# A change to a kernel

A Trainium2 kernel in raw Bass for eight cores. Each change is traced through the code before it is run; then its result is given, and at the end why.

## The inputs

From the reference program:

~~~python
kernel_name = 'mk_adj_ffn_d1_adj_r2_69e2d6'
~~~

The reference program's inputs, by name, type and shape, before any split over the cores:

~~~text
x: float32 [8, 1024, 256]
adj: int32 [8, 1024, 1024]
L0_gnn_attn_w: float32 [3, 512]
L0_gnn_attn_b: float32 [3]
L0_gnn_W1: float32 [3, 256, 1024]
L0_gnn_b1: float32 [3, 1024]
L0_gnn_W2: float32 [3, 1024, 256]
L0_gnn_b2: float32 [3, 256]
L0_gnn_g1: float32 [3, 256]
L0_gnn_beta1: float32 [3, 256]
L0_gnn_g2: float32 [3, 256]
L0_gnn_beta2: float32 [3, 256]
L0_ffn_ln_g: float32 [256]
L0_ffn_ln_b: float32 [256]
L0_ffn_attn_w: float32 [256, 256]
L0_ffn_attn_b: float32 [256]
L0_ffn_gate_w: float32 [8, 256]
L0_ffn_fc1_w: float32 [8, 1024, 256]
L0_ffn_fc1_b: float32 [8, 1024]
L0_ffn_fc2_w: float32 [8, 256, 1024]
L0_ffn_fc2_b: float32 [8, 256]
L0_ffn_next_w: float32 [256, 256]
L0_ffn_next_b: float32 [256]
~~~

## The kernel

This version passes the check below. Parts that the changes do not touch are left out, as marked.

~~~python
from contextlib import ExitStack
import concourse.bass as bass
from concourse import mybir
P = 128
F32 = mybir.dt.float32
BF16 = mybir.dt.bfloat16
F16 = mybir.dt.float16
I32 = mybir.dt.int32
ALU = mybir.AluOpType
ACT = mybir.ActivationFunctionType
CORES = 8
EPS = 1e-5
SLOPE = 0.2
NOT_NBR = 2.0 ** 100
LEAST = -(2.0 ** 120)
W_SCALE, IN_SCALE = 2.0 ** 8, 2.0 ** 4
def adj_ffn_kernel(nc, x, adj, attn_rows, attn_b, w1, w2, bias1, b2_rows, rows, norm_cols, ffn_cols, out_cols,
                   attn_w, next_w, eye, out):
    N, D = x.shape
    NT = N // P
    L = attn_rows.shape[0]
    KD = D // P
    STAGES = w1.shape[0]
    HID = w1.shape[2]
    KH = HID // P
    UR = 4
    U = UR * P
    HALVES = NT // UR
    GNN = L * HALVES
    W_SLOTS = 3
    HID_BUFS = 3
    W_CHUNK, W_BUFS = 1024, 4
    W1_CHUNKS = KD * HID // W_CHUNK
    CHUNKS = 2 * W1_CHUNKS
    assert HALVES == 2 and STAGES == L + HALVES and N == NT * P
    with ExitStack() as ctx:
        def sb(name, shape, dt=F32):
            return ctx.enter_context(nc.sbuf_tensor(name, shape, dt))
        def sem(name):
            return ctx.enter_context(nc.semaphore(name))
        X = sb("X", [P, NT, D + 1])
# ... lines 42 to 51 left out
        row_s = sb("row_s", [P, L, 4, D])
        attn_row = sb("attn_row", [P, L, 2, D])
# ... lines 54 to 56 left out
        ident = sb("ident", [P, P])
# ... lines 58 to 63 left out
        attn_bias = sb("attn_bias", [P, L])
# ... lines 65 to 75 left out
        G = sb("G", [P, NT])
        H = sb("H", [P, NT])
# ... lines 78 to 83 left out
        NORMS = 4
        stats = sb("stats", [P, NORMS, NT, 6])
        mv = sb("mv", [P, NORMS, NT, 2])
        var_e = sb("var_e", [P, NORMS, NT])
        rstd = sb("rstd", [P, NORMS, NT])
        shift = sb("shift", [P, NORMS, NT])
        neg_half = sb("neg_half", [P, NT])
        eps_row = sb("eps_row", [P, NT])
        act_tick = sb("act_tick", [P, 1])
        far_col = sb("far_col", [P, 1])
        prob_words = prob[:, :, :, :].rearrange("p a t u -> p (a t u)")
        adj_in = prob_words.bitcast(I32).rearrange("p (t n) -> p t n", t=NT)
        hid = prob_words[:, 0:KH * U].bitcast(F16).rearrange("p (k i u) -> p k i u", k=KH, i=2)
        late = prob_words[:, NT * U:2 * NT * U].rearrange("p (s d u) -> p s d u", d=KD, u=U)
        xfT, nT, x1T = late[:, 0], late[:, 1], late[:, 2:4]
        nbr_words = nbr[:, :, :].rearrange("p t n -> p (t n)").bitcast(F32).rearrange("p (s t d) -> p s t d", s=2, d=D)
# ... lines 100 to 104 left out
        agg = [ctx.enter_context(nc.psum_tensor(f"agg{i}", [P, 512], F32)) for i in range(UR)]
        ff = [ctx.enter_context(nc.psum_tensor(f"ff{i}", [P, 512], F32)) for i in range(2)]
        work = [ctx.enter_context(nc.psum_tensor(f"work{i}", [P, 512], F32)) for i in range(2)]
# ... lines 108 to 112 left out
        sum_bank = (agg, (ff[0], ff[1], agg[0], agg[1]))
        def nbr_bank(it):
            return (agg[0], agg[1], agg[3], agg[0])[it] if it < UR else work[0]
        x_loaded = [sem(f"x_loaded{i}") for i in range(HALVES)]
        adj_loaded = [sem(f"adj_loaded{i}") for i in range(NT)]
        attn_in = sem("attn_in")
        attn_row_in = sem("attn_row_in")
        rows_in = sem("rows_in")
        consts_in = sem("consts_in")
        chunk_in = [sem(f"chunk_in{i}") for i in range(W_BUFS)]
        xin_loaded = sem("xin_loaded")
        stored = sem("stored")
        ident_ready = sem("ident_ready")
        norm_consts = sem("norm_consts")
        ones_set = sem("ones_set")
        far_set = sem("far_set")
        cols_scaled = sem("cols_scaled")
        b2_added = sem("b2_added")
        nbr_made = sem("nbr_made")
        nbr_ready = sem("nbr_ready")
# ... lines 133 to 137 left out
        START = NORMS
        xn_ready = [sem(f"xn_ready{i}") for i in range(HALVES)]
        s_ready = sem("s_ready")
        s_done = sem("s_done")
        s_copied = sem("s_copied")
        cols_ready = sem("cols_ready")
        guard_ready = sem("guard_ready")
# ... lines 145 to 186 left out
        table_loaded = sem("table_loaded")
# ... lines 188 to 191 left out
        def splits(l):
            return ((0, CHUNKS + W1_CHUNKS), (CHUNKS + W1_CHUNKS, 3 * CHUNKS), (3 * CHUNKS, 4 * CHUNKS),
                    (4 * CHUNKS, STAGES * CHUNKS))[l]
        DVE_MASKS = [((0,) if l == 0 else (UR,), (2, 4, 7) if l == 0 else (3,))[half] for l in range(L) for half in range(HALVES)]
        def masks_before(u, t, by_dve):
            by = lambda v, n: sum((i in DVE_MASKS[v]) == by_dve for i in range(n))
            return sum(by(v, NT) for v in range(u)) + by(u, t + 1)
        OUT_COLS = (((0, U),), ((0, U // 2), (U // 2, U)))
        y_bank = (ff, work)
        next_bank = ((agg[2], agg[3]), (agg[0], agg[1]))
        def rows_of(tensor, t0, n):
            return tensor[t0 * P:(t0 + n) * P, :].rearrange("(t p) d -> p t d", p=P)
        @block.sync
        def _(sp):
            def load_chunk(c):
                s, i = divmod(c, CHUNKS)
                if c >= W_BUFS:
                    sp.wait_ge(w_split, c - W_BUFS + 1)
                if i < W1_CHUNKS:
                    k = W_CHUNK // HID
                    src = w1[s].rearrange("(k p) n -> p k n", p=P)[:, i * k:(i + 1) * k]
                else:
                    k = W_CHUNK // D
                    src = w2[s].rearrange("(k p) n -> p k n", p=P)[:, (i - W1_CHUNKS) * k:(i - W1_CHUNKS + 1) * k]
                sp.dma_start(chunk[:, c % W_BUFS].rearrange("p (k n) -> p k n", k=k), src).then_inc(chunk_in[c % W_BUFS], 16)
            sp.dma_start(X[:, 0:UR, 0:D], rows_of(x, 0, UR)).then_inc(x_loaded[0], 16)
            sp.dma_start(attn_row[:, 0:1], attn_rows[0:1].partition_broadcast(P)).then_inc(attn_row_in, 16)
            sp.dma_start(X[:, UR:NT, 0:D], rows_of(x, UR, UR)).then_inc(x_loaded[1], 16)
            sp.dma_start(ident[:], eye).then_inc(attn_in, 16)
            sp.dma_start(attn_bias[:], attn_b.partition_broadcast(P)).then_inc(attn_in, 16)
            for t in range(NT):
                sp.dma_start(adj_in[:, (t + UR) % NT], adj[t * P:(t + 1) * P, :]).then_inc(adj_loaded[t], 16)
            for dst, src in ((h[:, 0:L], b2_rows.partition_broadcast(P)), (row_s[:], rows.partition_broadcast(P))):
                sp.dma_start(dst, src).then_inc(rows_in, 16)
            for c in range(CHUNKS):
                load_chunk(c)
            for dst, src in ((bias1s[:], bias1), (norm_col[:], norm_cols), (ffn_col[:], ffn_cols), (out_col[:], out_cols),
                             (attn_row[:, 1:L], attn_rows[1:L].partition_broadcast(P)),
                             (attn_ws[:], attn_w.rearrange("(k p) n -> p k n", p=P)),
                             (next_ws[:], next_w.rearrange("(k p) n -> p k n", p=P))):
                sp.dma_start(dst, src).then_inc(consts_in, 16)
            for c in range(CHUNKS, (STAGES - 1) * CHUNKS):
                load_chunk(c)
            sp.wait_ge(guard_ready, GNN)
            sp.dma_start(x_in, rows_of(x, 0, NT)).then_inc(xin_loaded, 16)
            for c in range((STAGES - 1) * CHUNKS, STAGES * CHUNKS):
                load_chunk(c)
            for f in range(HALVES):
                for i, (a, b) in enumerate(OUT_COLS[f]):
                    for n in range(KD):
                        sp.wait_ge(out_ready, (f + i) * KD + n + 1)
                        sp.dma_start(out[n, :, f * U + a:f * U + b], oT[:, f, n, a:b]).then_inc(stored, 16)
            sp.wait_ge(stored, (1 + HALVES) * KD * 16)
        @block.gpsimd
        def _(pool):
            steps = [0]
            def step(ins):
                steps[0] += 1
                ins.then_inc(pool_step, 1)
                pool.wait_ge(pool_step, steps[0])
            def power(kind, a, b, count):
                which = kind % NORMS
                pool.wait_ge(var_ready[kind], count)
                step(pool.tensor_tensor(var_e[:, which, a:b], mv[:, which, a:b, 1], eps_row[:, a:b], ALU.add))
                pool.tensor_tensor(rstd[:, which, a:b], var_e[:, which, a:b], neg_half[:, a:b], ALU.pow)\
                    .then_inc(rstd_ready[kind], 1)
            def own_edge(it):
                pool.wait_ge(nbr_made, it + 1)
                own = nbr[:, it, it * P:(it + 1) * P]
                pool.tensor_tensor(own, own, off_diag[:], ALU.mult).then_inc(nbr_ready, 1)
            def mask(u, t):
                l, half = divmod(u, HALVES)
                if t in DVE_MASKS[u]:
                    return
                if l == 0:
                    pool.wait_ge(nbrt_ready, (half + 1) * UR)
                pool.wait_ge(t_ready, u * NT + t + 1)
                pool.tensor_tensor(prob[:, 1 - half, t], prob[:, 1 - half, t], nbr_t[:, t, half * U:(half + 1) * U], ALU.subtract)\
                    .then_inc(masked, 1)
            def add_b2(u, r):
                l, half = divmod(u, HALVES)
                t = half * UR + r
                pool.wait_ge(turn_done, (u + 1) * KD)
                step(pool.tensor_tensor(h[:, t], h[:, t], row_s[:, l, 0], ALU.mult))
                pool.tensor_tensor(h[:, t], h[:, t], row_s[:, l, 1], ALU.add).then_inc(eb_ready, 1)
            def affine(u, r):
                l, half = divmod(u, HALVES)
                t = half * UR + r
                pool.wait_ge(z_ready, u * UR + r + 1)
                step(pool.tensor_tensor(X[:, t, 0:D], h[:, t], row_s[:, l, 2], ALU.mult))
                pool.tensor_tensor(X[:, t, 0:D], X[:, t, 0:D], row_s[:, l, 3] if l < L - 1 else x_in[:, t], ALU.add)\
                    .then_inc(x_ready, 1)
            pool.memset(neg_half[:], -0.5).then_inc(norm_consts, 1)
            pool.memset(eps_row[:], EPS).then_inc(norm_consts, 1)
            pool.wait_ge(norm_consts, 2)
            power(START, 0, UR, 1)
            pool.wait_ge(attn_in, 2 * 16)
            pool.tensor_copy(ident16[:], ident[:]).then_inc(ident_ready, 1)
            step(pool.tensor_scalar(off_diag[:], ident[:], -1.0, 1.0, ALU.mult, ALU.add))
            power(START, UR, NT, 2)
            for it in range(UR):
                own_edge(it)
            pool.wait_ge(cols_ready, 1)
            for t in range(UR):
                pool.tensor_scalar(X[:, t, 0:D], X[:, t, 0:D], mv[:, 0, t, 0:1], rstd[:, 0, t:t + 1], ALU.subtract, ALU.mult)\
                    .then_inc(xn_ready[0], 1)
            for it in range(UR, UR + 2):
                own_edge(it)
            pool.wait_ge(rows_in, 2 * 16)
            for i in range(L):
                ins = pool.tensor_tensor(row_s[:, i, 1], row_s[:, i, 1], h[:, i], ALU.add)
            ins.then_inc(b2_added, 1)
            own_edge(UR + 2)
            for l in range(L):
                A, B = HALVES * l, HALVES * l + 1
                for t in range(UR if l else 0, NT):
                    mask(A, t)
                    if l == 0 and t == 1:
                        own_edge(UR + 3)
                for t in range(NT):
                    mask(B, t)
                for r in range(UR):
                    power(0, r, r + 1, A * UR + r + 1)
                for r in range(UR):
                    power(0, UR + r, UR + r + 1, B * UR + r + 1)
                    if l == L - 1 and r % 2:
                        pool.wait_ge(xin_loaded, 16)
                        for t in range(UR + 2) if r == 1 else range(UR + 2, NT):
                            step(pool.tensor_tensor(x_in[:, t], x_in[:, t], row_s[:, l, 3], ALU.add))
                if l == 0:
                    pool.wait_ge(b2_added, 1)
                for r in range(UR):
                    add_b2(A, r)
# ... lines 325 to 353 left out
        def _(dve):
# ... lines 355 to 357 left out
            def step(ins):
                steps[0] += 1
                ins.then_inc(dve_step, 1)
                return steps[0]
            def need(n):
                dve.wait_ge(dve_step, n)
            def reduce(in0, in1, op0, op1, start, accum):
                junks[0] += 1
                slot = junks[0] % 2
                if junk_steps[slot]:
                    need(junk_steps[slot])
                n = in0.shape[-1]
                junk_steps[slot] = step(dve.tensor_tensor_reduce(junk[:, slot, 0:n], in0, in1, 1.0, start, op0, op1, accum))
                return junk_steps[slot]
            def ask_rstd(kind, t, src, done=True):
                which = kind % NORMS
                need(step(dve.bn_stats(stats[:, which, t], src)))
                ins = dve.bn_aggr(mv[:, which, t], stats[:, which, t])
                if done:
                    ins.then_inc(var_ready[kind], 1)
            def make_shift(kind, a, b):
                which = kind % NORMS
                dve.scalar_tensor_tensor(shift[:, which, a:b], mv[:, which, a:b, 0], -1.0, rstd[:, which, a:b], ALU.mult, ALU.mult)\
                    .then_inc(shift_ready[kind], 1)
            def normalise(t):
                dve.tensor_scalar(X[:, t, 0:D], X[:, t, 0:D], mv[:, 0, t, 0:1], rstd[:, 0, t:t + 1], ALU.subtract, ALU.mult)\
                    .then_inc(xn_ready[1], 1)
            def columns(l, half):
                a, b = half * UR, (half + 1) * UR
                dve.wait_ge(s_ready, l * NT + b)
                step(dve.tensor_scalar(s8[:, a:b], s_ij[:, a:b, 1], 1.0 - SLOPE, None, ALU.mult))
                step(dve.tensor_scalar(s2[:, a:b], s_ij[:, a:b, 1], SLOPE, None, ALU.mult))
                dve.tensor_scalar(c8[:, a:b], s_ij[:, a:b, 0], attn_bias[:, l:l + 1], 1.0 - SLOPE, ALU.add, ALU.mult)\
                    .then_inc(cols_ready, 1)
            def row_max(l, half, it):
                if l == 0:
                    dve.wait_ge(nbr_ready, it + 1)
                copied = it in LATE_ROWS[l] and (l == 0 or half == 0)
                if copied:
                    dve.wait_ge(s_copied, l + HALVES if l else half + 1)
                dve.wait_ge(s_done, l * HALVES + half + 1)
                s_row = first_s[:, half] if copied else s_bank[half][:, 0:U]
                if half:
                    need(first_max[it])
                n = reduce(s_row, nbr[:, it, half * U:(half + 1) * U], ALU.subtract, ALU.max,
                           u_half[:, 0, it:it + 1] if half else LEAST, u_half[:, half, it:it + 1])
                if not half:
                    first_max[it] = n
            first_max = [0] * NT
            LATE_ROWS = (range(UR, NT), range(UR + 2, NT), range(UR + 2, NT))
            def make_guard(a, b, um, g, h, done):
                c = c8[:, a:b]
                need(steps[0])
                step(dve.scalar_tensor_tensor(g_part[:, a:b], um, -SLOPE, c, ALU.mult, ALU.add))
                need(step(dve.scalar_tensor_tensor(h_part[:, a:b], um, -1.0, c, ALU.mult, ALU.subtract)))
                step(dve.scalar_tensor_tensor(g, um, -1.0, g_part[:, a:b], ALU.mult, ALU.min))
                dve.scalar_tensor_tensor(h, um, -SLOPE, h_part[:, a:b], ALU.mult, ALU.min).then_inc(done, 1)
            def guard(u):
                a, b = u % HALVES * UR, (u % HALVES + 1) * UR
                dve.wait_ge(cols_ready, u + 1)
                make_guard(a, b, u_half[:, 1, a:b], G[:, a:b], H[:, a:b], guard_ready)
                if u >= HALVES and u % HALVES == 0:
                    need(steps[0])
                    dve.tensor_tensor(G_drop[:], G[:, a:b], near_G[:], ALU.subtract).then_inc(drop_ready, 1)
            def guard_near(l):
                dve.wait_ge(cols_ready, l * HALVES + 1)
                make_guard(0, UR, u_half[:, 0, 0:UR], near_G[:], near_H[:], near_guard)
            def scores(u, t):
                l, half = divmod(u, HALVES)
                bank = g_bank[half]
                if l and half == 0 and t < UR:
                    bank = near_g_bank
                    if t == 0:
                        dve.wait_ge(near_bcast, l)
                        dve.wait_ge(near_h_copied, l)
                        dve.wait_ge(cols_ready, l * HALVES + 1)
                elif t == (UR if l and half == 0 else 0):
                    dve.wait_ge(bcast_done, u + 1)
                    dve.wait_ge(h_copied, u + 1)
                    dve.wait_ge(cols_ready, (l + 1) * HALVES if u else 1)
                if u == 0 and t == UR:
                    dve.wait_ge(cols_ready, HALVES)
                dve.scalar_tensor_tensor(prob[:, 1 - half, t], bank[:, 0:U], s8[:, t:t + 1], H_row[:, half], ALU.add, ALU.max)\
                    .then_inc(t_ready, 1)
                if t in DVE_MASKS[u]:
                    if u < HALVES:
                        dve.wait_ge(nbrt_ready, (half + 1) * UR)
                    dve.wait_ge(t_ready, u * NT + t + 1)
                    dve.tensor_tensor(prob[:, 1 - half, t], prob[:, 1 - half, t], nbr_t[:, t, half * U:(half + 1) * U], ALU.subtract)\
                        .then_inc(dve_masked, 1)
            def first_sums(u, rows):
# ... lines 449 to 458 left out
                if u == 0:
                    dve.wait_ge(b2_added, 1)
                sums = [near_sum[:, r] if near else sum_bank[half][r] for r in range(UR)]
                tile = [half * UR + r for r in range(UR)]
# ... lines 463 to 466 left out
                for r in rows:
                    need(done[r])
                    dve.scalar_tensor_tensor(h[:, tile[r]], sums[r][:, 0:D], rden[:, tile[r]:tile[r] + 1], X[:, tile[r], 0:D],
                                             ALU.mult, ALU.add).then_inc(agg_moved, 1)
                for r in rows:
                    dve.wait_ge(agg_moved, u * UR + r + 1)
# ... lines 473 to 476 left out
            def first_shift(u, r):
                dve.wait_ge(rstd_ready[0], u * UR + r + 1)
                t = u % HALVES * UR + r
                make_shift(0, t, t + 1)
            def turned_low(u, d):
                l, half = divmod(u, HALVES)
                dve.wait_ge(hT_high, u * KD + d + 1)
                n = step(dve.scalar_tensor_tensor(hT_rest[:, d], turn_bank[d][:, 0:U], norm_col[:, l, 0, d:d + 1],
                                                  inT[:, half, 0, d], ALU.mult, ALU.subtract))
                need(n)
                dve.tensor_scalar(inT[:, half, 1, d], hT_rest[:, d], norm_col[:, l, 1, d:d + 1], None, ALU.add)\
                    .then_inc(hT_low, 1)
            def hidden_low(u, k):
                dve.wait_ge(hid_high, u * KH + k + 1)
                dve.tensor_tensor(hid[:, k, 1], hid32[:, (u * KH + k) % HID_BUFS], hid[:, k, 0], ALU.subtract).then_inc(hid_low, 1)
            def split_low(c):
                s, i = divmod(c, CHUNKS)
                w, i = divmod(i, W1_CHUNKS)
                a, b = i * W_CHUNK, (i + 1) * W_CHUNK
                high, low = [(w1s, w2s)[w][:, s % W_SLOTS, j].rearrange("p k n -> p (k n)")[:, a:b] for j in range(2)]
                dve.wait_ge(w_high, c + 1)
                dve.scalar_tensor_tensor(low, chunk[:, c % W_BUFS], W_SCALE, high, ALU.mult, ALU.subtract).then_inc(w_split, 1)
            def second_sum(u, r):
                l, half = divmod(u, HALVES)
                t = half * UR + r
                n = u * UR + r + 1
                dve.wait_ge(sums_done, n)
                dve.wait_ge(eb_ready, n)
                dve.scalar_tensor_tensor(h[:, t], ff[r % 2][:, 0:D], 1.0 / W_SCALE, h[:, t], ALU.mult, ALU.add)\
                    .then_inc(ff_moved, 1)
# ... lines 507 to 519 left out
            def second_shift(u, r):
                l, half = divmod(u, HALVES)
                t = half * UR + r
                if l + 1 < L:
                    need(steps[0])
                dve.wait_ge(rstd_ready[1], u * UR + r + 1)
                if l + 1 < L:
                    dve.tensor_scalar(s_ij[:, t], s_mid[:, t], rstd[:, 1, t:t + 1], None, ALU.mult).then_inc(s_ready, 1)
                make_shift(1, t, t + 1)
            def front_stats(f, r):
                dve.wait_ge(x_ready, (GNN - HALVES + f) * UR + r + 1)
                ask_rstd(2, f * UR + r, X[:, f * UR + r, 0:D])
            def front_first(f, r):
                t = f * UR + r
                dve.wait_ge(rstd_ready[2], t + 1)
                dve.tensor_scalar(h[:, t], X[:, t, 0:D], mv[:, 2, t, 0:1], rstd[:, 2, t:t + 1], ALU.subtract, ALU.mult)\
                    .then_inc(n1_ready, 1)
                dve.wait_ge(n1_ready, t + 1)
                ask_rstd(3, t, h[:, t])
            def front_shift(f, r):
                t = f * UR + r
                dve.wait_ge(rstd_ready[3], t + 1)
                make_shift(3, t, t + 1)
            def front_second(f, r):
                t = f * UR + r
                dve.wait_ge(rstd_ready[3], t + 1)
                dve.tensor_scalar(z2[:, t], h[:, t], mv[:, 3, t, 0:1], rstd[:, 3, t:t + 1], ALU.subtract, ALU.mult)\
                    .then_inc(front_ready, 1)
            def attention_out(f):
                for d in range(KD):
                    dve.wait_ge(attn_done, f * KD + d + 1)
                    dve.wait_ge(front_moved, f * 3 * KD + d + 1)
                    n = step(dve.scalar_tensor_tensor(xfT[:, d], work[d][:, 0:U], ffn_col[:, 2, d:d + 1], xfT[:, d],
                                                      ALU.add, ALU.add))
                    need(n)
                    need(step(dve.tensor_scalar(inT[:, f, 0, d], xfT[:, d], IN_SCALE, None, ALU.mult)))
                    dve.scalar_tensor_tensor(inT[:, f, 1, d], xfT[:, d], IN_SCALE, inT[:, f, 0, d], ALU.mult, ALU.subtract)\
                        .then_inc(xa_split, 1)
            def output(f):
                dve.wait_ge(front_moved, (f + 1) * 3 * KD)
                for i, (a, b) in enumerate(OUT_COLS[f]):
                    for n in range(KD):
                        dve.wait_ge(o_gelu, (f + i) * KD + n + 1)
                        dve.tensor_tensor(oT[:, f, n, a:b], oT[:, f, n, a:b], x1T[:, f, n, a:b], ALU.add).then_inc(out_ready, 1)
            def score_rows(part):
                if part == 0:
# ... lines 566 to 570 left out
                if part == 1:
                    for i in range(1, L):
                        for w in range(2):
                            step(dve.tensor_tensor(attn_row[:, i, w], attn_row[:, i, w], row_s[:, i - 1, 2], ALU.mult))
                if part == 2:
                    need(steps[0])
                    step(dve.tensor_reduce(neg_sum[:, 1:L], attn_row[:, 1:L], mybir.AxisListType.X, ALU.add))
                if part == 3:
                    need(steps[0])
                    step(dve.tensor_tensor(attn_bias[:, 1:L], attn_bias[:, 1:L], k_dot[:, 1:L, 1], ALU.add))
                    need(step(dve.tensor_scalar(neg_sum[:, 1:L], neg_sum[:, 1:L], -1.0, None, ALU.mult)))
            def start_dots(w, a, b):
                for t in range(a, b):
                    reduce(X[:, t, 0:D], attn_row[:, 0, w], ALU.mult, ALU.add, 0.0, s_raw[:, t, w:w + 1])
            def start_scores(w, a, b):
                need(steps[0])
                need(step(dve.scalar_tensor_tensor(s_mid[:, a:b, w], mv[:, 0, a:b, 0], neg_sum[:, 0, w:w + 1], s_raw[:, a:b, w],
                                                   ALU.mult, ALU.subtract)))
                dve.wait_ge(rstd_ready[START], HALVES)
                return dve.scalar_tensor_tensor(s_ij[:, a:b, w], s_mid[:, a:b, w], -1.0, rstd[:, 0, a:b], ALU.mult, ALU.mult)
            dve.memset(X[:, :, D:D + 1], 1.0).then_inc(ones_set, 1)
            dve.memset(far_col[:], NOT_NBR).then_inc(far_set, 1)
            for half in range(HALVES):
                tiles = range(half * UR, (half + 1) * UR)
                dve.wait_ge(x_loaded[half], 16)
                for t in tiles:
                    step(dve.bn_stats(stats[:, 0, t], X[:, t, 0:D]))
                need(steps[0])
                for t in tiles:
                    ins = dve.bn_aggr(mv[:, 0, t], stats[:, 0, t])
                ins.then_inc(var_ready[START], 1)
                if half == 0:
                    dve.wait_ge(attn_row_in, 16)
                    step(dve.tensor_reduce(neg_sum[:, 0:1], attn_row[:, 0:1], mybir.AxisListType.X, ALU.add))
                start_dots(1, half * UR, (half + 1) * UR)
            start_scores(1, 0, NT).then_inc(s_ready, NT)
            start_dots(0, 0, UR)
            need(step(start_scores(0, 0, UR)))
            dve.wait_ge(attn_in, 2 * 16)
            columns(0, 0)
            for l in range(L):
                A, B = HALVES * l, HALVES * l + 1
                chunks = iter(range(*splits(l)))
                if l == 0:
                    for it in range(0, UR, 2):
                        for half in range(HALVES):
                            row_max(l, half, it)
                            row_max(l, half, it + 1)
                    guard(A)
                    start_dots(0, UR, NT)
                    scores(A, 0)
                    need(step(start_scores(0, UR, NT)))
                    columns(0, 1)
                    for t in range(1, NT):
                        scores(A, t)
                        if t <= UR:
                            normalise(UR + t - 1)
                            for it in (UR + (t - 1) // 2 * 2, UR + (t - 1) // 2 * 2 + 1):
                                row_max(l, (t - 1) % 2, it)
                        if t == UR:
                            guard(B)
                else:
                    late = LATE_ROWS[l]
                    for it in range(UR):
                        row_max(l, 1, it)
                    guard(A)
                    scores(A, UR - 1)
                    row_max(l, 1, UR)
                    scores(A, UR)
                    row_max(l, 1, UR + 1)
                    scores(A, UR + 1)
                    for it in late:
                        row_max(l, 0, it)
                        if it == late[0]:
                            scores(A, UR + 2)
                        row_max(l, 1, it)
                    guard(B)
                    scores(A, UR + 3)
# ... lines 649 to 751 left out
        @block.scalar
        def _(act):
            tables = [0]
            def table(function):
                if tables[0]:
                    act.wait_ge(table_loaded, tables[0])
                act.activation(act_tick[:], ident[:, 0:1], function).then_inc(table_loaded, 1)
                tables[0] += 1
            def normalise(kind, count, dst, src, t, done):
                which = kind % NORMS
                act.wait_ge(shift_ready[kind], count)
                act.activation(dst, src, ACT.Identity, scale=rstd[:, which, t:t + 1], bias=shift[:, which, t:t + 1])\
                    .then_inc(done, 1)
            def neighbours(it):
                act.wait_ge(adj_loaded[it], 16)
                act.activation(nbr[:, it], adj_in[:, (it + UR) % NT], ACT.Relu, scale=-NOT_NBR, bias=far_col[:, 0:1]).then_inc(nbr_made, 1)
            def neighbours_turned(it):
                act.wait_ge(nbrt_done, it + 1)
                src = nbr_bank(it)[:, :].bitcast(BF16).rearrange("p (t n) -> p t n", n=P)
                act.activation(nbr_t[:, :, it * P:(it + 1) * P], src, ACT.Copy).then_inc(nbrt_ready, 1)
            def copy_s(l, half):
                if l == 0:
                    act.wait_ge(guard_ready, 1)
                else:
                    act.wait_ge(ff_moved, (l * HALVES - 1) * UR + 1)
                act.activation(first_s[:, half], s_bank[half][:, 0:U], ACT.Copy).then_inc(s_copied, 1)
            def copy_h(u):
                act.wait_ge(h_bcast, u + 1)
                if u >= HALVES and u % HALVES == 0:
                    act.wait_ge(t_ready, u * NT + UR)
                act.activation(H_row[:, u % HALVES], h_bank[:, 0:U], ACT.Copy).then_inc(h_copied, 1)
            def copy_near_h(l):
                act.wait_ge(near_h_bcast, l)
                act.activation(H_row[:, 0], near_h_bank[:, 0:U], ACT.Copy).then_inc(near_h_copied, 1)
            def make_factor(l):
                act.wait_ge(drop_ready, l)
                act.activation(factor[:], G_drop[:], ACT.Exp).then_inc(factor_ready, 1)
            def move_near(l, r):
                act.wait_ge(near_agg_done, (l - 1) * UR + r + 1)
                act.activation(near_sum[:, r], agg[r][:, 0:D + 1], ACT.Copy).then_inc(near_moved, 1)
            def exps(u, t):
                by_dve = t in DVE_MASKS[u]
                act.wait_ge(dve_masked if by_dve else masked, masks_before(u, t, by_dve))
                act.activation(prob[:, 1 - u % HALVES, t], prob[:, 1 - u % HALVES, t], ACT.Exp, bias=s2[:, t:t + 1])\
                    .then_inc(probs_ready, 1)
            def first_norm(u, r):
                t = u % HALVES * UR + r
                normalise(0, u * UR + r + 1, h[:, t], h[:, t], t, h_ready)
            def second_norm(u, r):
                t = u % HALVES * UR + r
                normalise(1, u * UR + r + 1, h[:, t], h[:, t], t, z_ready)
            def turned(u):
                l, half = divmod(u, HALVES)
                for d in range(KD):
                    act.wait_ge(turn_done, u * KD + d + 1)
                    act.activation(inT[:, half, 0, d], turn_bank[d][:, 0:U], ACT.Identity,
                                   scale=norm_col[:, l, 0, d:d + 1], bias=norm_col[:, l, 1, d:d + 1]).then_inc(hT_high, 1)
            def gelu(u, k):
                n = u * KH + k
                stage = u // HALVES if u < GNN else L + u - GNN
                act.wait_ge(hid_done, n + 1)
                if n >= HID_BUFS:
                    act.wait_ge(hid_low, n - HID_BUFS + 1)
                act.activation(hid32[:, n % HID_BUFS], work[k % 2][:, 0:U], ACT.Gelu, bias=bias1s[:, stage, k:k + 1],
                               scale=1.0 / (W_SCALE * IN_SCALE)).then_inc(gelu_done, 1)
            def hidden_high(u, k):
                n = u * KH + k
                act.wait_ge(gelu_done, n + 1)
                act.activation(hid[:, k, 0], hid32[:, n % HID_BUFS], ACT.Copy).then_inc(hid_high, 1)
            def hidden(u, k):
                if k == KH - 1:
                    hidden_high(u, k - 1)
                gelu(u, k)
                if 0 < k < KH - 1:
                    hidden_high(u, k - 1)
                if k == KH - 1:
                    hidden_high(u, k)
            def split_high(c):
                s, i = divmod(c, CHUNKS)
                w, i = divmod(i, W1_CHUNKS)
                high = (w1s, w2s)[w][:, s % W_SLOTS, 0].rearrange("p k n -> p (k n)")[:, i * W_CHUNK:(i + 1) * W_CHUNK]
                act.wait_ge(chunk_in[c % W_BUFS], (c // W_BUFS + 1) * 16)
                act.activation(high, chunk[:, c % W_BUFS], ACT.Copy, scale=W_SCALE).then_inc(w_high, 1)
            def front_second(f, r):
                t = f * UR + r
                normalise(3, t + 1, z2[:, t], h[:, t], t, front_ready)
            def front_moves(f, a, b):
                for i in range(a, b):
                    which, d = divmod(i, KD)
                    act.wait_ge(front_done, f * 3 * KD + i + 1)
                    if which == 0:
                        act.activation(xfT[:, d], agg[d][:, 0:U], ACT.Copy).then_inc(front_moved, 1)
                    elif which == 1:
                        act.activation(nT[:, d], agg[2 + d][:, 0:U], ACT.Identity, scale=ffn_col[:, 0, d:d + 1],
                                       bias=ffn_col[:, 1, d:d + 1]).then_inc(front_moved, 1)
                    else:
                        act.activation(x1T[:, f, d], agg[d][:, 0:U], ACT.Copy).then_inc(front_moved, 1)
            def expert_out(f, d, i=0):
                a, b = OUT_COLS[f][i]
                act.wait_ge(sums_done, GNN * UR + (f + i) * KD + d + 1)
                act.activation(yT[:, d, a:b], y_bank[i][d][:, 0:b - a], ACT.Identity, scale=1.0 / W_SCALE, bias=out_col[:, f, d:d + 1])\
                    .then_inc(yT_ready, 1)
            def last_gelu(f, i=0):
                a, b = OUT_COLS[f][i]
                for n in range(KD):
                    act.wait_ge(next_done, (f + i) * KD + n + 1)
                    act.activation(oT[:, f, n, a:b], next_bank[i][n][:, 0:b - a], ACT.Gelu, bias=out_col[:, HALVES, n:n + 1])\
                        .then_inc(o_gelu, 1)
            act.wait_ge(attn_in, 2 * 16)
            table(ACT.Exp)
            act.wait_ge(far_set, 1)
            for it in range(UR):
                neighbours(it)
            for it in range(UR):
                neighbours_turned(it)
            for it in range(2):
                neighbours(UR + it)
            for half in range(HALVES):
                copy_s(0, half)
            for l in range(L):
                A, B = HALVES * l, HALVES * l + 1
                chunks = iter(range(*splits(l)))
                if l:
                    make_factor(l)
                copy_h(A)
# ... lines 877 to 880 left out
                for t in range(UR if l else 0, NT):
                    exps(A, t)
                    if l and t == UR:
                        for r in range(UR):
                            move_near(l, r)
                    if l and UR < t:
                        split_high(next(chunks))
                    if t == (UR, NT - 2, NT - 2)[l]:
                        copy_h(B)
                    if l == 0 and t < 2:
                        neighbours(UR + 2 + t)
                    if l == 0 and t < UR - 1:
                        neighbours_turned(UR + 1 + t)
                for t in range(NT):
                    exps(B, t)
                    if l == 0 and t % 2:
                        split_high(next(chunks))
# ... lines 898 to 964 left out
        def _(pe):
            def turn_neighbours(it):
                pe.wait_ge(nbr_ready, it + 1)
                if it == UR - 1 or it > UR:
                    pe.wait_ge(nbrt_ready, it if it > UR else 1)
                bank = nbr_bank(it)[:, :].bitcast(BF16)
                for t in range(NT):
                    ins = pe.transpose(bank[:, t * P:(t + 1) * P], nbr[:, it, t * P:(t + 1) * P], ident16[:])
                ins.then_inc(nbrt_done, 1)
            def s_rows(l, half):
                for r in range(UR):
                    t = half * UR + r
                    pe.wait_ge(s_ready, l * NT + t + 1)
                    ins = pe.transpose(s_bank[half][:, r * P:(r + 1) * P], s_ij[:, t, 1:2].to_broadcast([P, P]), ident[:])
                ins.then_inc(s_done, 1)
            def broadcast(u):
                half = u % HALVES
                pe.wait_ge(guard_ready, u + 1)
                if half:
                    pe.wait_ge(h_copied, u)
                    if u == 1:
                        pe.wait_ge(nbrt_ready, NT)
                for bank, col, done in ((h_bank, H, h_bcast), (g_bank[half], G, bcast_done)):
                    for r in range(UR):
                        t = half * UR + r
                        ins = pe.transpose(bank[:, r * P:(r + 1) * P], col[:, t:t + 1].to_broadcast([P, P]), ident[:])
                    ins.then_inc(done, 1)
            def broadcast_near(l):
                pe.wait_ge(near_guard, l)
                pe.wait_ge(hT_low, l * HALVES * KD)
                pe.wait_ge(gelu_done, l * HALVES * KH)
                for bank, col, done in ((near_h_bank, near_H, near_h_bcast), (near_g_bank, near_G, near_bcast)):
                    for r in range(UR):
                        ins = pe.transpose(bank[:, r * P:(r + 1) * P], col[:, r:r + 1].to_broadcast([P, P]), ident[:])
                    ins.then_inc(done, 1)
            def aggregate(u, r, t):
# ... lines 1001 to 1004 left out
                        pe.wait_ge(xn_ready[t // UR], t % UR + 1)
                        pe.wait_ge(ones_set, 1)
                    else:
                        pe.wait_ge(x_ready, (l - 1) * NT + t + 1)
                near = l and half == 0
                if half == t == 0 and agg[r] is s_bank[0]:
                    pe.wait_ge(s_copied, l + HALVES if l else 1)
                if near and t == UR:
                    pe.wait_ge(near_moved, (l - 1) * UR + r + 1)
                if t == 0 and half == 0 and l:
                    pe.wait_ge(hT_low, u * KD)
                if t == 0 and half and r >= 2:
                    pe.wait_ge(agg_moved, (u - 1) * UR + r - 1)
                ins = pe.matmul(sum_bank[half][r][:, 0:D + 1], prob[:, 1 - half, t, r * P:(r + 1) * P], X[:, t, :],
                                start=(t == 0 or bool(near) and t == UR),
                                stop=(t == NT - 1 or bool(near) and t == UR - 1))
                if near and t == UR - 1:
                    ins.then_inc(near_agg_done, 1)
# ... lines 1023 to 1037 left out
            PARTS = ((0, 0), (1, 0), (0, 1))
# ... lines 1039 to 1055 left out
            FIRST_TWO = ((0, 0, KH - 2), (1, 0, KH - 4), (0, KH - 2, KH), (1, KH - 4, KH))
# ... lines 1057 to 1074 left out
            def front_turn(f, a, b):
                pe.wait_ge(front_ready, (f + 1) * UR)
                for i in range(a, b):
                    which, d = divmod(i, KD)
                    if which == 2:
                        pe.wait_ge(front_moved, f * 3 * KD + d + 1)
                    for r in range(UR):
                        t = f * UR + r
                        src = (h[:, t], z2[:, t], X[:, t, 0:D])[which]
                        ins = pe.transpose(agg[d + 2 * (which == 1)][:, r * P:(r + 1) * P], src[:, d * P:(d + 1) * P], ident[:])
                    ins.then_inc(front_done, 1)
            def attention(f):
                pe.wait_ge(gelu_done, (GNN + f) * KH)
                for d in range(KD):
                    for c in range(KD):
                        pe.wait_ge(front_moved, f * 3 * KD + KD + c + 1)
                        ins = pe.matmul(work[d][:, 0:U], attn_ws[:, c, d * P:(d + 1) * P], nT[:, c], start=(c == 0), stop=(c == KD - 1))
                    ins.then_inc(attn_done, 1)
# ... lines 1093 to 1112 left out
            def last_product(f, i=0):
                a, b = OUT_COLS[f][i]
                for c in range(KD):
                    pe.wait_ge(yT_ready, (f + i) * KD + c + 1)
                    for n in range(KD):
                        if f and c == 0 and i == 0:
                            pe.wait_ge(o_gelu, n + 1)
                        ins = pe.matmul(next_bank[i][n][:, 0:b - a], next_ws[:, c, n * P:(n + 1) * P], yT[:, c, a:b],
                                        start=(c == 0), stop=(c == KD - 1))
                        if c == KD - 1:
                            ins.then_inc(next_done, 1)
            pe.wait_ge(attn_in, 2 * 16)
            for half in range(HALVES):
                s_rows(0, half)
            pe.wait_ge(ident_ready, 1)
            for it in range(UR):
                turn_neighbours(it)
            for l in range(L):
                A, B = HALVES * l, HALVES * l + 1
# ... lines 1132 to 1135 left out
                for t in range(NT):
                    for r in range(UR):
                        aggregate(A, r, t)
                    if l and t == 0:
                        s_rows(l, 1)
                    if l and t == 2:
                        broadcast(A)
                    if l == 0 and t < 2:
                        turn_neighbours(UR + 2 + t)
                    if t == (UR - 1, NT - 3, NT - 3)[l]:
                        broadcast(B)
                for pair in ((0, 1), (2, 3)):
                    for t in range(NT):
                        for r in pair:
                            aggregate(B, r, t)
                        if pair[0] and t == NT - 4:
# ... lines 1152 to 1192 left out
def kernel(**inputs):
# ... lines 1194 to 1197 left out
    B, N, D = a["x"].shape
    E = a["L0_ffn_fc1_w"].shape[0]
    L = a["L0_gnn_W1"].shape[0]
    HALVES = 2
    def columns(v):
        return np.swapaxes(v.reshape(*v.shape[:-1], v.shape[-1] // P, P), -1, -2)
# ... lines 1204 to 1230 left out
    args = [nc.dram_tensor(f"in_{k}", maps[0][k].shape, mybir.dt.from_np(maps[0][k].dtype), kind="ExternalInput").ap() for k in order]
    out = nc.dram_tensor("out", (D // P, P, N), F32, kind="ExternalOutput").ap()
# ... lines 1233 to 1236 left out
~~~

## The check

Each version is built for the chip and then run in the instruction-level simulator with its race detector on. The run must end, and the outputs must be finite and agree with the reference within bounds. A version can fail by a data race, a semaphore race, a deadlock, NaN or inf, wrong values, a read of memory that it has not written, or a refusal by the build. The simulator fills memory that was never written with NaN and refuses most reads of bytes that still belong to an earlier tile.

## Change 1, to the kernel above

~~~diff
--- before.py
+++ after.py
@@ -116,6 +116,7 @@
         x_loaded = [sem(f"x_loaded{i}") for i in range(HALVES)]
         adj_loaded = [sem(f"adj_loaded{i}") for i in range(NT)]
         attn_in = sem("attn_in")
+        ident_in = sem("ident_in")
         attn_row_in = sem("attn_row_in")
         rows_in = sem("rows_in")
         consts_in = sem("consts_in")
@@ -214,11 +215,8 @@
                     k = W_CHUNK // D
                     src = w2[s].rearrange("(k p) n -> p k n", p=P)[:, (i - W1_CHUNKS) * k:(i - W1_CHUNKS + 1) * k]
                 sp.dma_start(chunk[:, c % W_BUFS].rearrange("p (k n) -> p k n", k=k), src).then_inc(chunk_in[c % W_BUFS], 16)
-            sp.dma_start(X[:, 0:UR, 0:D], rows_of(x, 0, UR)).then_inc(x_loaded[0], 16)
-            sp.dma_start(attn_row[:, 0:1], attn_rows[0:1].partition_broadcast(P)).then_inc(attn_row_in, 16)
-            sp.dma_start(X[:, UR:NT, 0:D], rows_of(x, UR, UR)).then_inc(x_loaded[1], 16)
-            sp.dma_start(ident[:], eye).then_inc(attn_in, 16)
-            sp.dma_start(attn_bias[:], attn_b.partition_broadcast(P)).then_inc(attn_in, 16)
+            for half in range(HALVES):
+                sp.dma_start(X[:, half * UR:(half + 1) * UR, 0:D], rows_of(x, half * UR, UR)).then_inc(x_loaded[half], 16)
             for t in range(NT):
                 sp.dma_start(adj_in[:, (t + UR) % NT], adj[t * P:(t + 1) * P, :]).then_inc(adj_loaded[t], 16)
             for dst, src in ((h[:, 0:L], b2_rows.partition_broadcast(P)), (row_s[:], rows.partition_broadcast(P))):
@@ -285,7 +283,7 @@
             pool.memset(eps_row[:], EPS).then_inc(norm_consts, 1)
             pool.wait_ge(norm_consts, 2)
             power(START, 0, UR, 1)
-            pool.wait_ge(attn_in, 2 * 16)
+            pool.wait_ge(ident_in, 16)
             pool.tensor_copy(ident16[:], ident[:]).then_inc(ident_ready, 1)
             step(pool.tensor_scalar(off_diag[:], ident[:], -1.0, 1.0, ALU.mult, ALU.add))
             power(START, UR, NT, 2)
@@ -295,19 +293,17 @@
             for t in range(UR):
                 pool.tensor_scalar(X[:, t, 0:D], X[:, t, 0:D], mv[:, 0, t, 0:1], rstd[:, 0, t:t + 1], ALU.subtract, ALU.mult)\
                     .then_inc(xn_ready[0], 1)
-            for it in range(UR, UR + 2):
+            for it in range(UR, NT):
                 own_edge(it)
-            pool.wait_ge(rows_in, 2 * 16)
-            for i in range(L):
-                ins = pool.tensor_tensor(row_s[:, i, 1], row_s[:, i, 1], h[:, i], ALU.add)
-            ins.then_inc(b2_added, 1)
-            own_edge(UR + 2)
             for l in range(L):
                 A, B = HALVES * l, HALVES * l + 1
                 for t in range(UR if l else 0, NT):
                     mask(A, t)
-                    if l == 0 and t == 1:
-                        own_edge(UR + 3)
+                if l == 0:
+                    pool.wait_ge(rows_in, 2 * 16)
+                    for i in range(L):
+                        ins = pool.tensor_tensor(row_s[:, i, 1], row_s[:, i, 1], h[:, i], ALU.add)
+                    ins.then_inc(b2_added, 1)
                 for t in range(NT):
                     mask(B, t)
                 for r in range(UR):
@@ -392,9 +388,9 @@
             def row_max(l, half, it):
                 if l == 0:
                     dve.wait_ge(nbr_ready, it + 1)
-                copied = it in LATE_ROWS[l] and (l == 0 or half == 0)
+                copied = it in LATE_ROWS[l] and half == 0
                 if copied:
-                    dve.wait_ge(s_copied, l + HALVES if l else half + 1)
+                    dve.wait_ge(s_copied, l + 1)
                 dve.wait_ge(s_done, l * HALVES + half + 1)
                 s_row = first_s[:, half] if copied else s_bank[half][:, 0:U]
                 if half:
@@ -405,6 +401,7 @@
                     first_max[it] = n
             first_max = [0] * NT
             LATE_ROWS = (range(UR, NT), range(UR + 2, NT), range(UR + 2, NT))
+            LATER_MAX = ((), ((0, 4),), ((0, 5),), ((1, 4),), ((1, 5),), ((0, 6), (0, 7)), ((1, 6), (1, 7)), ())
             def make_guard(a, b, um, g, h, done):
                 c = c8[:, a:b]
                 need(steps[0])
@@ -606,7 +603,7 @@
             start_scores(1, 0, NT).then_inc(s_ready, NT)
             start_dots(0, 0, UR)
             need(step(start_scores(0, 0, UR)))
-            dve.wait_ge(attn_in, 2 * 16)
+            dve.wait_ge(attn_in, 16)
             columns(0, 0)
             for l in range(L):
                 A, B = HALVES * l, HALVES * l + 1
@@ -625,9 +622,9 @@
                         scores(A, t)
                         if t <= UR:
                             normalise(UR + t - 1)
-                            for it in (UR + (t - 1) // 2 * 2, UR + (t - 1) // 2 * 2 + 1):
-                                row_max(l, (t - 1) % 2, it)
-                        if t == UR:
+                        for half, it in LATER_MAX[t]:
+                            row_max(l, half, it)
+                        if t == UR + 2:
                             guard(B)
                 else:
                     late = LATE_ROWS[l]
@@ -755,7 +752,7 @@
             def table(function):
                 if tables[0]:
                     act.wait_ge(table_loaded, tables[0])
-                act.activation(act_tick[:], ident[:, 0:1], function).then_inc(table_loaded, 1)
+                act.activation(act_tick[:], far_col[:], function).then_inc(table_loaded, 1)
                 tables[0] += 1
             def normalise(kind, count, dst, src, t, done):
                 which = kind % NORMS
@@ -857,17 +854,18 @@
                     act.wait_ge(next_done, (f + i) * KD + n + 1)
                     act.activation(oT[:, f, n, a:b], next_bank[i][n][:, 0:b - a], ACT.Gelu, bias=out_col[:, HALVES, n:n + 1])\
                         .then_inc(o_gelu, 1)
-            act.wait_ge(attn_in, 2 * 16)
+            act.dma_start(attn_row[:, 0:1], attn_rows[0:1].partition_broadcast(P)).then_inc(attn_row_in, 16)
+            act.dma_start(ident[:], eye).then_inc(ident_in, 16)
+            act.dma_start(attn_bias[:], attn_b.partition_broadcast(P)).then_inc(attn_in, 16)
+            act.wait_ge(far_set, 1)
             table(ACT.Exp)
-            act.wait_ge(far_set, 1)
             for it in range(UR):
                 neighbours(it)
             for it in range(UR):
                 neighbours_turned(it)
-            for it in range(2):
-                neighbours(UR + it)
-            for half in range(HALVES):
-                copy_s(0, half)
+            for it in range(UR, NT):
+                neighbours(it)
+            copy_s(0, 0)
             for l in range(L):
                 A, B = HALVES * l, HALVES * l + 1
                 chunks = iter(range(*splits(l)))
@@ -885,10 +883,8 @@
                             move_near(l, r)
                     if l and UR < t:
                         split_high(next(chunks))
-                    if t == (UR, NT - 2, NT - 2)[l]:
+                    if t == (NT - 1, NT - 2, NT - 2)[l]:
                         copy_h(B)
-                    if l == 0 and t < 2:
-                        neighbours(UR + 2 + t)
                     if l == 0 and t < UR - 1:
                         neighbours_turned(UR + 1 + t)
                 for t in range(NT):
@@ -1008,7 +1004,7 @@
                         pe.wait_ge(x_ready, (l - 1) * NT + t + 1)
                 near = l and half == 0
                 if half == t == 0 and agg[r] is s_bank[0]:
-                    pe.wait_ge(s_copied, l + HALVES if l else 1)
+                    pe.wait_ge(s_copied, l + 1)
                 if near and t == UR:
                     pe.wait_ge(near_moved, (l - 1) * UR + r + 1)
                 if t == 0 and half == 0 and l:
@@ -1121,7 +1117,7 @@
                                         start=(c == 0), stop=(c == KD - 1))
                         if c == KD - 1:
                             ins.then_inc(next_done, 1)
-            pe.wait_ge(attn_in, 2 * 16)
+            pe.wait_ge(ident_in, 16)
             for half in range(HALVES):
                 s_rows(0, half)
             pe.wait_ge(ident_ready, 1)
@@ -1142,7 +1138,7 @@
                         broadcast(A)
                     if l == 0 and t < 2:
                         turn_neighbours(UR + 2 + t)
-                    if t == (UR - 1, NT - 3, NT - 3)[l]:
+                    if t == (NT - 2, NT - 3, NT - 3)[l]:
                         broadcast(B)
                 for pair in ((0, 1), (2, 3)):
                     for t in range(NT):
~~~

### Trace

1. The diff, hunk by hunk.
- New semaphore `ident_in`.
- SP: X loads in a loop; the `attn_row`, `ident` and `attn_bias` loads leave SP.
- Pool: waits `ident_in` 16; own edges 4..7 run together; the `b2_added` block moves after `mask(A, 7)`.
- DVE `row_max`: only half 0 reads `first_s`, with threshold l + 1; `LATER_MAX` is new; the `attn_in` wait is 16; `guard(B)` runs after t = 6.
- ACT `table`: reads `far_col` instead of `ident`.
- ACT prologue: three DMAs, `far_set` before the table, neighbours 4..7 before `copy_s(0, 0)`, no `copy_s(0, 1)`; `copy_h(B)` at t = 7 for l = 0.
- PE: `s_copied` threshold l + 1, wait on `ident_in`, `broadcast(B)` at t = 6 for l = 0.

2. New semaphore counts. `ident_in` receives one increment of 16, and PE and Pool wait for 16. `attn_in` now receives only the bias load, and DVE waits 16. `attn_row_in` still receives 16. Each has one DMA in flight, so no partial count can stand for another transfer. The Trainium skill's page on DMA says that 16 means all data landed. ACT is a legal HWDGE queue for plain loads. Closed.

3. Does anything read `ident` without its load? PE waits `ident_in`. Pool's `ident16` copy and `off_diag` wait too. ACT's only printed read of `ident` was `table`, and it now reads `far_col`. Later PE transposes follow the first wait. Closed.

4. `s_copied`. Before, it was 2 at l = 0, then 3 and 4. Now `copy_s(0, 0)` gives 1, and the later half-0 copies give 2 and 3. Both readers ask for l + 1: 1, 2, 3. No printed wait keeps the old count.

5. Is `s_bank[1]` still intact when `row_max(0, 1, 4..7)` reads it? The bank assignments are left out. For l > 0 the same function reads `s_bank[1]` directly for rows 4..7, while `broadcast(A)` may run after guard A and while aggregate A writes all four `agg` banks. So it is none of `h_bank`, `g_bank[0]` or `agg`. It may equal `g_bank[1]`, but `broadcast(B)` waits `guard_ready` 2, which comes after every row maximum by `need(steps[0])`. What remains is `work[0]`, written by `turn_neighbours(4..7)`. That function has no printed wait on `s_copied`, and in the passing code it would have had to be ordered against `copy_s(0, 1)` too. The printed lines show no overlap; the exact bank stays unseen.

6. Row coverage of `LATER_MAX`: t = 1 (0,4), t = 2 (0,5), t = 3 (1,4), t = 4 (1,5), t = 5 (0,6),(0,7), t = 6 (1,6),(1,7), t = 7 none. Each half-1 row follows its half-0 row, so `first_max[it]` is set. All eight pairs occur once, before `guard(B)` at t = 6.

7. Is there a cycle at l = 0? ACT makes neighbours 0..3, turns them, makes 4..7 from `adj_loaded`, and then waits `guard_ready` 1. DVE's guard A needs `nbr_ready` 4 and the two `s_done`. Pool's own edges 4..7 need `nbr_made` 8, which ACT gives before any wait on guard. `scores(A, 1)` then `row_max(0, 0, 4)` needs `nbr_ready` 5 and `s_copied` 1: both come. `mask(A, 1)` needs `nbrt_ready` 4: present.

8. Middle and last trips. PE turns 6 after aggregate t = 0 and waits `nbrt_ready` 6, which ACT gives after `exps(A, 0)`; turn 7 waits 7, given after `exps(A, 1)`; ACT's last turned copy at t = 2 waits for that transpose. At t = 6 DVE does scores, four rows' worth of maxima across t = 5 and 6, then guard B; PE's broadcast follows aggregate t = 6, and ACT's `copy_h(B)` follows `exps(A, 7)`. `scores(A, 7)` does not need the broadcast. `scores(B, 0)` then finds `bcast_done` 2 and `h_copied` 2. No cycle.

9. The `b2_added` block. Pool reaches it after `mask(A, 7)`, needing only `t_ready` 8 and `rows_in` 32. DVE waits for it in `first_sums(0)`, later than its `scores(A, 7)`. `h[:, 0:L]` is still read before DVE writes h, because of that wait. The visible `score_rows` parts read `row_s[..., 2]`, which this block does not write; part 0 is left out. Closed on the printed lines.

10. Is `adj_in` overwritten early? Adjacency tiles 4..7 sit in slots 0..3, words 0..4095, which are `prob[:, 0]`. Half A writes `prob[:, 1]`, slots 4..7, read by neighbours 0..3, which precede `nbr_ready` 4. Half B writes `prob[:, 0]` after guard B, hence after `nbr_ready` 8. Ordered.

11. The table activation. The old input was column 0 of `ident`, values 0 or 1, giving 1 or e. The new input is `far_col[:]`, and `dve.memset(far_col[:], NOT_NBR)` with `NOT_NBR = 2.0 ** 100` fills it. `far_set` orders the read, so nothing is unwritten. But the first call is `table(ACT.Exp)`, with default scale and bias. exp(1.27e30) lies far beyond fp32, whose largest value is near e^88.7. The result in `act_tick` is +inf on all 128 partitions, on every schedule.

12. Does that inf matter? No printed line reads `act_tick`, so the output values stay right. The failure list nevertheless names NaN or inf without limiting it to outputs. Elsewhere the kernel keeps its sentinel finite, and its exponentials of masked scores go to 0 rather than upward. This line is the only one whose result newly overflows. The Trainium skill's ScalarE page maps +Inf to +Inf, and does not give a finite cap for exp.

13. Weighing. The reordering shows no cycle and the counts agree. The riskiest reordered access is the direct read of `s_bank[1]`, supported by the later layers' use. The overflow in `act_tick` is certain and is met almost at once; whether it ends the run depends on finiteness being tested on intermediate results. The forecast is an inf on the way, with a real chance of a pass because the value is never consumed.

Verdict before the run: it produces NaN or inf (chance of passing: 42 in 100).

### Result

The version produced NaN or inf.

~~~text
NonfiniteError: dt.float32@far_col_set:[[1, 128], [1, 1]]_acted has 128 nonfinite elements, 100%
~~~

## Trying a fix

Step 11 found this fault: the message's `far_col` input and 128 nonfinite elements, 100%, match `table(ACT.Exp)` on 2^100 in every partition. The repair must supply a finite argument without restoring the `ident` wait; every table call shares this line.

~~~diff
--- before.py
+++ after.py
@@ -753,5 +753,5 @@
                 if tables[0]:
                     act.wait_ge(table_loaded, tables[0])
-                act.activation(act_tick[:], far_col[:], function).then_inc(table_loaded, 1)
+                act.activation(act_tick[:], far_col[:], function, scale=1.0 / NOT_NBR).then_inc(table_loaded, 1)
                 tables[0] += 1
             def normalise(kind, count, dst, src, t, done):
~~~

The scale 2^-100 is a normal fp32 number and turns 2^100 into exactly 1, so Exp gives about 2.72, as the largest element of `ident` did, and Gelu stays finite too. `far_col` keeps its value for `neighbours`. No wait, count or buffer changes. The remaining risk is a fault hidden behind this early stop, mainly the direct reads of `s_bank[1]` by late rows of layer 0, whose bank is not printed. A pass is likely. Chance of passing: 83 in 100.

The patched version passed the check.

The old argument, 2^100, was itself finite; what the repair had to supply was an argument whose exponential is finite in fp32. The run confirms that the scaled argument of 1 for `table` clears the failure, and it accepts the reordering as a whole, though no hunk was tested alone and the patched version was not run on a chip. The patch cures the fault: the overflow itself is gone, with no wait, buffer or overlap given up. That all table calls share the line holds for the one printed helper; its later calls are left out, so their functions, Gelu included, were a guess.

## Why change 1 failed

The deciding rule comes from the check: a nonfinite activation result fails even if nothing reads it. An fp32 exponential overflows above about 88.7, so ordering the read behind `far_set` makes the operand written but not safe. Before the change, `ident[:, 0:1]` held 0 or 1 and kept the same dummy call at 1 or e. No printed line reads `act_tick`, so only the checker objects as far as the printed code shows. The chip was not run.

The trace in hindsight. The forecast was right, and step 11 decided it. Recounted: `s_copied` 1, 2, 3 against l + 1; eight `LATER_MAX` pairs, each once; slots 0..3 of `adj_in` as words 0..4095 of `prob[:, 0]`. Step 4's later copies, step 5's bank for `s_bank[1]` and step 8's copy of turned tile 4 rest on left-out lines, and step 5 argues partly from the passing code. That argument does not carry over: an order between `turn_neighbours` and ACT's `copy_s(0, 1)` would not by itself order DVE's new direct reads of `s_bank[1]`. The result settles step 12's doubt: an activation's intermediate result is tested for finiteness. The reordering of steps 5 to 10 stands unchanged in the patched version, so the check accepts it together with the scaled argument.

To carry over. When a dummy activation that loads a table gets a new input, evaluate the function on the value that input actually holds: this check rejects a nonfinite result even if it is never read.
